# A change to a kernel

A Trainium2 kernel in raw Bass. Each change is traced through the code before it is run; then its result is given, and at the end why.

## The inputs

From the reference program:

~~~python
kernel_name = 'mk_adj_preln_d4_adj_512_2d96b9'
~~~

The reference program's inputs, by name, type and shape:

~~~text
x: float32 [3327, 512]
adj: int32 [3327, 3327]
L0_gnn_W_self: float32 [512, 512]
L0_gnn_b_self: float32 [512]
L0_gnn_W_nb: float32 [512, 512]
L0_gnn_b_nb: float32 [512]
L0_gnn_W_comb: float32 [1024, 512]
L0_gnn_b_comb: float32 [512]
L1_gnn_W: float32 [8, 512, 64]
L1_gnn_a: float32 [8, 128]
L2_gnn_W: float32 [4, 128, 128]
L2_gnn_a: float32 [4, 256]
L3_gnn_W: float32 [512, 512]
L3_gnn_a1: float32 [512]
L3_gnn_a2: float32 [512]
~~~

## The kernel

This version passes the check below. Parts that the changes do not touch are left out, as marked.

~~~python
import concourse.bass as bass
from concourse import mybir
from contextlib import ExitStack
N, D, P = 3327, 512, 128
NT = 26
LAST = N - (NT - 1) * P
NEG = -9000000000000000.0
HEADS = [1, 8, 4, 1]
FP32 = mybir.dt.float32
I32 = mybir.dt.int32
BF16 = mybir.dt.bfloat16
FP16 = mybir.dt.float16
U32 = mybir.dt.uint32
ALU = mybir.AluOpType
ACT = mybir.ActivationFunctionType
AX = mybir.AxisListType
NK = 16
LROW = 20
NSEG = 5
SEG = 666
PART = SEG + 8
HALF = 256
ROW = 2 * HALF + 8
WIDE = 2 * HALF + 16
LOW = -1e30
GUESS = float(0x5F3759DF - (1 << 30) - (1 << 22))
TILES_WITH = [26, 25, 21, 16, 11, 7, 4, 2, 1, 1, 1, 1, 1, 1, 1]
SLOTS = [sum(t < n for n in TILES_WITH) for t in range(NT)]
TOTAL = sum(SLOTS)
ORDER = [24, 23, 22] + [t for pair in zip([1, 2, 3, 0, 4, 5, 6, 7, 8, 9], [21, 20, 19, 18, 17, 16, 15, 14, 13, 12]) for t in pair] + [10, 11, 25]
FIRST = [sum(SLOTS[t] for t in ORDER[:s]) for s in range(NT + 1)]
NS = 32
PAIRS = {1: 0, 2: 0, 3: 0, 4: 1, 5: 1, 6: 2, 7: 2, 8: 2, 15: 4}
def units(l, t):
    pairs = PAIRS[SLOTS[t]] if l == 1 else 0
    return [(2 * k, 2) for k in range(pairs)] + [(k, 1) for k in range(2 * pairs, SLOTS[t])]
def units_ahead(l, s):
    return sum(len(units(i, t)) for i in range(1, l + 1) for t in (ORDER if i < l else ORDER[:s]))
class Signals(dict):
    def __init__(self, nc, ctx, prefix):
        super().__init__()
        self.nc, self.ctx, self.prefix = nc, ctx, prefix
    def __missing__(self, name):
        self[name] = self.ctx.enter_context(self.nc.semaphore(self.prefix + name))
        return self[name]
class Steps:
    def __init__(self, e, sem):
        self.e, self.sem, self.n = e, sem, 0
    def __call__(self, instruction):
        instruction.then_inc(self.sem, 1)
        self.n += 1
    def wait(self):
        if self.n:
            self.e.wait_ge(self.sem, self.n)
def rows(t):
    return min(P, N - t * P)
def pieces(t):
    return [(0, P)] if t < NT - 1 else [(0, 112), (112, LAST)]
def places():
    base, before, held, at = {}, {}, [None] * NS, 0
    for l in range(4):
        for s, t in enumerate(ORDER):
            if at + SLOTS[t] > NS:
                at = 0
            base[l, s] = at
            for k in range(SLOTS[t]):
                before[l, s, k] = held[at]
                held[at] = (l, s, k)
                at += 1
    return base, before
def dense(nc, ctx, g, dr):
    f, WE, st, ident = g["f"], g["WE"], g["small"], g["ident"]
    S = Signals(nc, ctx, "n_")
    ps, ps2 = g["psum"][:, 0, :], g["psum"][:, 1, :]
    brow, ones = g["brow"], g["ones"]
    hT = f(0, 4 * N).rearrange("p (k n) -> p k n", n=N)
    WH = f(13312, NT * D).rearrange("p (t o) -> p t o", o=D)
    base = 13312 * 2
    DB, U = f(base, N), f(base + 3328, N)
    ADJ = f(base + 6656, N).bitcast(I32)
    V = f(base + 9984, N)
    PT = f(base + 13312, NT * P).rearrange("p (t i) -> p t i", i=P)
    WDB = f(base + 13312, 4 * P).rearrange("p (k i) -> p k i", i=P)
    assert base + 13312 + NT * P <= g["arena_words"]
    XT, YT, VT, H, HT, BI = (f(base + D * k, D) for k in range(6))
    W = f(base + 3328, 4 * D).rearrange("p (k o) -> p k o", k=4)
# ... lines 87 to 89 left out
    def got(e, name):
        e.wait_ge(S[name], 1)
        e.sem_clear(S[name])
    def step(e, name, instruction):
        instruction.then_inc(S[name], 1)
        e.wait_ge(S[name], 1)
        e.sem_clear(S[name])
    def sync(e):
        def at(i):
            return bass.ds(nc.s_assert_within(i * P - ((i + 7) >> 5), 0, N - P, skip_runtime_bounds_check_because="i < 26"), P)
        def move(dst, src, **how):
            e.dma_start(dst, src, **how).then_inc(S["moved"], 16)
            e.wait_ge(S["moved"], 16)
            e.sem_clear(S["moved"])
        def add_rows(l, i):
            move(XT, (dr["x"] if l <= 1 else dr["XS"][l - 2])[at(i), :])
            if l:
                move(YT, dr["Y"][at(i), :])
            if l == 1:
                move(VT, dr["V"][at(i), :])
            e.sem_inc(S["vector_turn"], 1)
            if l:
                got(e, "sync_turn")
                move((dr["out"] if l == 4 else dr["XS"][l - 1])[at(i), :], XT)
                if l < 4:
                    e.sem_inc(S["vector_turn"], 1)
        for l in range(4):
            NH, F = HEADS[l], D // HEADS[l]
# ... lines 118 to 154 left out
    def tensor(e):
        def product(w, n):
            for k in range(4):
                last = e.matmul(ps[:, 0:n], HT[:, k * P:(k + 1) * P], w(k), start=k == 0, stop=k == 3)
            return last
        for l in range(4):
            NH, F = HEADS[l], D // HEADS[l]
# ... lines 162 to 194 left out
    def vector(e):
        def v(instruction):
            step(e, "v_step", instruction)
# ... lines 198 to 212 left out
        mean, scale, shift, hv, t = st[:, 6:7], st[:, 8:9], st[:, 9:10], st[:, 13:14], st[:, 14:15]
        for l in range(4):
            NH, F = HEADS[l], D // HEADS[l]
# ... lines 216 to 237 left out
            for h in range(NH):
# ... lines 239 to 245 left out
                with e.Fori(0, NT):
# ... lines 247 to 269 left out
                    got(e, "vector_turn")
                    e.tensor_scalar(V[:, 0:F], ps2[:, 0:F], st[:, 12:13], None, ALU.mult).then_inc(S["sync_turn"], 1)
        with e.Fori(0, NT):
            add_rows(4)
    def scalar(e):
        for l in range(4):
            with e.Fori(0, NT):
                if l == 3:
                    got(e, "scalar_turn")
                    e.activation(VT, VT, ACT.Exp).then_inc(S["vector_turn"], 1)
                got(e, "scalar_turn")
                e.activation(H, XT, ACT.Relu, bias=st[:, 9:10], scale=st[:, 8:9]).then_inc(S["tensor_turn"], 1)
            for h in range(HEADS[l] if l else 0):
                with e.Fori(0, NT):
                    got(e, "scalar_turn")
                    e.activation(U, U, ACT.Exp, bias=st[:, 11:12], accum_out=st[:, 10:11]).then_inc(S["vector_turn"], 1)
    def gpsimd(e):
        pass
    return dict(sync=sync, tensor=tensor, vector=vector, scalar=scalar, gpsimd=gpsimd)
def edges(nc, ctx, g, dr):
    f, psum = g["f"], g["psum"]
    ident, WE = g["ident"], g["WE"]
    S = Signals(nc, ctx, "s_")
    at = [0]
    def take(n, shape=None, dt=None):
        v = f(at[0], n)
        at[0] += n
        if dt is not None:
            v = v.bitcast(dt)
        return v if shape is None else v.rearrange(shape[0], **shape[1])
    by_tile = lambda n: ("p (t c) -> p t c", dict(t=NT))
    X = take(NT * D, ("p (t o) -> p t o", dict(o=D)))
    WLF = [take(4 * WIDE) for _ in range(2)]
    W0 = [w[:, 0:4 * D].rearrange("p (k o) -> p k o", k=4) for w in WLF]
    WL = [w.rearrange("p (k a o) -> p k a o", k=4, a=2) for w in WLF]
    R, LR = take(NT * LROW, by_tile(LROW)), take(NT * LROW, by_tile(LROW))
    IDX, IDP, NID = take(NT * NK, by_tile(NK), U32), take(NT * NK, by_tile(NK), U32), take(NT, None, U32)
    EMPTY, SHARE = (take(NT * NK, by_tile(NK)) for _ in range(2))
    SM = take(2 * NT * 8, ("p (a t h) -> p a t h", dict(a=2, h=8)))
    COUNT, DEG, RDEG, CAP = take(NT), take(NT), take(NT), take(NT)
    HS = take(4 * NT, ("p (k t) -> p k t", dict(k=4)))
    B3, ones16 = take(HALF, None, BF16), take(P // 2, None, BF16)
    UPPER = take(P)
    NCL = NK + 1
    CLASS = take(NCL)
    KIND, AHEAD, ONES = take(NCL * NT), take(NCL * NT + 1), take(NCL * NT)
    RANK, RANK8 = take(NT), take(NT * 8, ("p (t c) -> p t c", dict(c=8)))
    RANKI, TILEI, TILEF, ADDR = take(NT, None, I32), take(NT, None, I32), take(NT), take(NT, None, U32)
    PICK, COLUMN, CAND2, tmp16 = take(NSEG * 8, None, U32), take(NSEG * 8), take(NSEG * 8), take(NK)
    START, EIGHT = take(NSEG), take(4, None, FP16)
    ST6, MV = take(NT * 6, ("p (t c) -> p t c", dict(c=6))), take(NT * 2, ("p (t c) -> p t c", dict(c=2)))
    RS, NM, HV, TT = take(NT), take(NT), take(NT), take(NT)
    hsum, mrow, fl, LONE = take(4), take(ROW), take(5), take(NT - 1)
    small = [take(20) for _ in range(2)]
    H = take(D)
    HT = [take(D, ("p (k i) -> p k i", dict(k=4))) for _ in range(2)]
    WO = [take(WIDE) for _ in range(2)]
    VO = take(D)
    ring = at[0]
    GB = take(NS * WIDE, ("p (n o) -> p n o", dict(o=WIDE)))
    after = at[0]
    at[0] = ring
    S1, S2, PA, PB = (take(4 * D, ("p (k o) -> p k o", dict(k=4))) for _ in range(4))
    MARK = [take(NSEG * PART // 2, None, FP16) for _ in range(2)]
    AB = WO[1][:, 0:D]
    assert at[0] <= after
    at[0] = after
    ADJ = [take(NSEG * SEG) for _ in range(2)]
    assert at[0] <= g["arena_words"], at[0]
    at[0] = after
    XV = [take(2 * D) for _ in range(3)]
    E = [take(NK * 8) for _ in range(2)]
    most, rden = take(8), take(8)
    Y = [take(D) for _ in range(2)]
    assert at[0] <= g["arena_words"], at[0]
    p_t, p_small, p_bias = psum[:, 1, :], psum[:, 4, :], psum[:, 3, :]
    p_prep, p_own = [psum[:, 5, :], psum[:, 6, :]], [psum[:, 2, :], psum[:, 3, :]]
    p_before, p_count = psum[:, 0, 0:NCL * NT], psum[:, 7, 0:NCL * NT]
    p_num = [psum[:, 2, :], psum[:, 3, :], psum[:, 0, :]]
    p_wh, p_sc = psum[:, 6:8, 0:HALF + 8], psum[:, 5, 0:16]
    prep = [(1.7, ("turn", 0))] + [(3.5, ("mix", 0, k)) for k in range(4)] + [(3.5, ("bias", 0)), (1.7, ("turn", 1))]
    prep += [(3.5, ("mix", 1, k)) for k in range(4)] + [(4.4, ("bias", 1))]
    work = prep + [(1.95, ("own", t, which, part)) for t in range(NT) for which in range(2) for part in range(2)]
    total, spent = sum(w for w, _ in work), 0.0
    JOBS = [[] for _ in range(NT + 1)]
# ... lines 355 to 358 left out
    BANKS = [("turn", 0), ("mix", 0), ("turn", 1), ("mix", 1), ("turn", 3)]
    GROUPS = [(0, 5), (5, 13), (13, NT)]
    REDUCES = {7: (1, 0), 9: (1, 1), 12: (2, 0), 14: (2, 1), 18: (3, 0), 20: (3, 1)}
    NORMS = {2: 0, 5: 1, 8: 2}
    BASE, BEFORE = places()
    STEP_OF_LAST = ORDER.index(NT - 1)
    SETUP = dict(ident=2, xpad=3, mark=7, eight=8, start=9, id=11, upper=13, mrow=18, ones=19, we=20, ones16=21, classes=22, line=23,
                 sm=24, cap=24 + len(set(SLOTS)))
    def bank(kind, which, k):
        return 4 * BANKS.index((kind, which)) + k
    def wait_pieces(e, name, t, n):
        e.wait_ge(S[name + "_0"], 16 * n)
        if t == NT - 1:
            e.wait_ge(S[name + "_1"], 16)
    def start_pieces(e, name, t, dst, src):
        for q, (a, b) in enumerate(pieces(t)):
            e.dma_start(dst(a, b), src(a, b)).then_inc(S[f"{name}_{q}"], 16)
    def wait_gather(e, l, s):
        e.wait_ge(S[f"gather{s % 8}"], 16 * (l * sum(SLOTS[t] for t in ORDER[s % 8::8]) + sum(SLOTS[t] for t in ORDER[s % 8:s + 1:8])))
    def wait_used(e, l, s, k):
        n = FIRST[s] + k + 1
        if l == 0:
            e.wait_ge(S["added"], n)
        elif l < 3:
            e.wait_ge(S["summed"], units_ahead(l, s) + max(i for i, (first, _) in enumerate(units(l, ORDER[s])) if first <= k) + 1)
        else:
            e.wait_ge(S["blended"], n)
    def wait_num_read(e, l, s):
        if l < 3:
            e.wait_ge(S["x_new"], l * NT + s + 1)
        else:
            e.wait_ge(S["y"], s + 1)
    def wait_products(e, m):
        if m < NT:
            e.wait_ge(S["own_self"], m + 1)
        else:
            e.wait_ge(S["proj"], m - NT + 1)
    def wait_stored(e, l, s):
        e.wait_ge(S[f"stored{s % 2}"], 16 * (l * NT // 2 + s // 2 + 1))
        if s == STEP_OF_LAST:
            e.wait_ge(S["stored_end"], 16 * (l + 1))
    def halves(v):
        return v.rearrange("p (a o) -> p a o", a=2)
    def sync(e):
        def load_adj(t):
            if t >= 2:
                e.wait_ge(S["mark"], t - 1)
            if t == NT - 1:
                e.wait_ge(S["adjpad"], 1)
            buf = ADJ[t % 2].bitcast(I32)
            start_pieces(e, f"adj{t % 2}", t, lambda a, b: buf[a:b, 0:N], lambda a, b: dr["adj"][t * P + a:t * P + b, :])
        def load_x(k):
            a, b = GROUPS[k]
            b = min(b, NT - 1)
            e.dma_start(X[:, a:b, :], dr["x"][a * P:b * P, :].rearrange("(t p) o -> p t o", p=P)).then_inc(S[f"x{k}"], 16)
            if k == 2:
                e.wait_ge(S["setup"], SETUP["xpad"])
                t = NT - 1
                start_pieces(e, "xc", t, lambda a, b: X[a:b, t, :], lambda a, b: dr["x"][t * P + a:t * P + b, :])
        def keep_x(k):
            a, b = GROUPS[k]
            b = min(b, NT - 1)
            e.wait_ge(S[f"x{k}"], 16)
            e.dma_start(dr["XV"][a * P:b * P, D:2 * D].rearrange("(t p) o -> p t o", p=P), X[:, a:b, :]).then_inc(S["x_kept"], 16)
            if k == 2:
                t = NT - 1
                wait_pieces(e, "xc", t, 1)
                for a, b in pieces(t):
                    e.dma_start(dr["XV"][t * P + a:t * P + b, D:2 * D], X[a:b, t, :]).then_inc(S["x_kept"], 16)
# ... lines 428 to 458 left out
        for l in range(4):
# ... lines 460 to 480 left out
            elif l == 2:
                e.wait_ge(S["hsum"], 3)
                e.dma_start(dr["T"][3][N, 0:D].rearrange("(k p) -> p k", p=P), hsum, allow_slow_non_contiguous=True).then_inc(S["mean_out"], 16)
                e.dma_start(dr["T"][3][N:N + 1, D:ROW], mrow[0:1, HALF:HALF + 8]).then_inc(S["mean_out"], 16)
        for k in range(5):
# ... lines 486 to 488 left out
    def tensor(e):
        def prep_bank(n, fn):
            if n >= 2:
                e.wait_ge(S["bank_out"], n - 1)
            for c in range(3):
                fn(p_prep[n % 2], c)
            fn(p_prep[n % 2], 3).then_inc(S["bank_in"], 1)
        def turn(which):
            src = S2 if which == 3 else PA
            e.wait_ge(S["w3" if which == 3 else f"pa{which}"], 16)
            e.wait_ge(S["setup"], SETUP["ident"])
            for k in range(4):
                prep_bank(bank("turn", which, k),
                          lambda to, c: e.transpose(to[:, c * P:(c + 1) * P], src[:, c, k * P:(k + 1) * P], ident))
        def mix(which, k):
            w = (PB, S2)[which]
            e.wait_ge(S["bank_out"], bank("turn", which, 3) + 1)
            e.wait_ge(S[f"pb{which}"], 16)
            prep_bank(bank("mix", which, k),
                      lambda to, c: e.matmul(to, S1[:, c, k * P:(k + 1) * P], w[:, c, :], start=c == 0, stop=c == 3))
        def bias(which):
            w = (PB, S2)[which]
            e.wait_ge(S[f"bcol{which}"], 16)
            e.wait_ge(S[f"pb{which}"], 16)
            for c in range(4):
                last = e.matmul(p_bias[0:1, :], g["bcol"][:, c:c + 1], w[:, c, :], start=which == 0 and c == 0, stop=False)
            last.then_inc(S["bias_mm"], 1)
            if which:
                e.wait_ge(S["bcomb"], 16)
                e.wait_ge(S["setup"], SETUP["ones"])
                e.matmul(p_bias[0:1, :], g["ones"][0:1, 0:1], g["brow"][0:1, 1, :], start=False, stop=True).then_inc(S["bias_sum"], 1)
        def turn_rows(src, n, m):
            if m:
                e.wait_ge(S["ht"], 4 * m)
            for k in range(4):
                last = e.transpose(p_t[:, k * P:k * P + n], src[0:n, k * P:(k + 1) * P], ident[0:n, 0:n])
            last.then_inc(S["tr"], 1)
        def node_tr(t, m, src=None):
            e.wait_ge(S["h"], m + 1)
            turn_rows(H if src is None else src, rows(t), m)
        def own(t, which, part):
            n = rows(t)
            if t == 0 and which == part == 0:
                node_tr(0, 0)
            if part == 0:
                e.wait_ge(S["ht"], 4 * (t + 1))
                e.wait_ge(S["bank_out"], bank("mix", which, 3) + 1)
                if which:
                    e.wait_ge(S["b3"], 3 * 16)
                    e.wait_ge(S["setup"], SETUP["ones16"])
                elif t == 0:
                    e.wait_ge(S["bias_row"], 1)
                if t:
                    e.wait_ge(S[("own_row", "v_row")[which]], t)
            for k in (2 * part, 2 * part + 1):
                last = e.matmul(p_own[which][0:n, :], HT[t % 2][:, k, 0:n], W0[which][:, k, :], start=k == 0, stop=k == 3 and which == 0)
            if part and which == 0:
                last.then_inc(S["own_nb"], 1)
            if part and which:
                e.matmul(p_own[1][0:n, :], ones16[0:3, 0:n], B3[0:3, :], start=False, stop=True).then_inc(S["own_self"], 1)
            if (which, part) == (0, 0) and t + 1 < NT:
                node_tr(t + 1, t + 1)
        def do(job):
            if job[0] == "turn":
                turn(job[1])
            elif job[0] == "mix":
                mix(job[1], job[2])
            elif job[0] == "bias":
                bias(job[1])
            else:
                own(job[1], job[2], job[3])
# ... lines 560 to 562 left out
        e.wait_ge(S["kinds"], 1)
        e.wait_ge(S["setup"], SETUP["upper"])
        e.matmul(p_before, UPPER, KIND, start=True, stop=True)
        e.matmul(p_count, g["ones"], KIND, start=True, stop=True).then_inc(S["counts"], 1)
        for job in JOBS[NT]:
            do(job)
        def products(l, s, k):
            t, m = ORDER[s], (l + 1) * NT + s
            n, ht = rows(t), HT[m % 2]
            e.wait_ge(S["ht"], 4 * m + k + 1)
            if k == 0:
                if s == 0:
                    e.wait_ge(S[f"wl{l}"], 32)
                    e.wait_ge(S["we"], 2)
                if m == NT:
                    e.wait_ge(S["ranked"], 1)
                else:
                    e.wait_ge(S["scored_row"], m - NT)
            for a in range(2):
                last = e.matmul(p_wh[0:n, a, :], ht[:, k, 0:n], WL[l][:, k, a, :], start=k == 0, stop=k == 3)
            if k == 3:
                last.then_inc(S["proj"], 1)
        def scores_of(s):
            t, m = ORDER[s], 3 * NT + s
            n = rows(t)
            e.wait_ge(S["scored_row"], m - NT)
            for k in range(4):
                e.wait_ge(S["ht"], 4 * m + k + 1)
                last = e.matmul(p_sc[0:n, :], HT[m % 2][:, k, 0:n], WE[:, 2, k, :], start=k == 0, stop=k == 3)
            last.then_inc(S["proj"], 1)
        def sums(l, s, n):
            i, of = l * NT + s, units(l, ORDER[s])
            if n == 0:
                if l == 1 and s < 3:
                    e.wait_ge(S["v_row"], NT)
                    e.wait_ge(S["own_row"], NT)
                else:
                    wait_num_read(e, *(divmod(i - 3, NT) if s >= 3 else (l - 1, NT - 1)))
            e.wait_ge(S["weighed"], units_ahead(l, s) + n + 1)
            e.matmul(p_num[s % 3].rearrange("p (a o) -> p a o", a=2), ident, halves(GB[:, BASE[l, s] + of[n][0], :])[:, :, 0:HALF],
                     start=n == 0, stop=n == len(of) - 1).then_inc(S["summed"], 1)
        def mean(l):
            e.wait_ge(S["hsum"], l + 1)
            for a in range(2):
                for k in range(4):
                    last = e.matmul(p_t[0:1, a * HALF:(a + 1) * HALF], hsum[:, k:k + 1], WL[l][:, k, a, 0:HALF], start=k == 0, stop=k == 3)
            last.then_inc(S["mean"], 1)
            e.wait_ge(S["mrow"], l + 1)
        node_tr(ORDER[0], NT)
        for s in range(NT):
            for k in range(4):
                products(0, s, k)
                if s + 1 < NT and k == (1 if s == NT - 2 else 3):
                    node_tr(ORDER[s + 1], NT + s + 1)
        e.wait_ge(S["fl"], 1)
        e.matmul(p_small[:, 0:1], g["ones"], fl[:, 4:5], start=True, stop=True).then_inc(S["flag_mm"], 1)
        mean(0)
        for l in (1, 2):
            for r in range(1, NT + 4):
                if 0 <= r - 4 < NT:
                    node_tr(ORDER[r - 4], (l + 1) * NT + r - 4, None if l == 1 else WO[(r - 4) % 2])
                n = len(units(l, ORDER[r - 1])) if r - 1 < NT else 0
                for k in range(max(n, 4)):
# ... lines 626 to 633 left out
        for s, t in enumerate(ORDER):
            m, n = 4 * NT + s, rows(t)
            e.wait_ge(S["blended"], FIRST[s + 1])
            turn_rows(Y[s % 2], n, m)
            e.wait_ge(S["ht"], 4 * (m + 1))
            if s == 0:
                e.wait_ge(S["w_end"], 16)
# ... lines 641 to 647 left out
    def scalar(e):
        def turn(which):
            if which == 1:
                e.wait_ge(S["bank_in"], bank("mix", 0, 3) + 1)
            if which == 3:
                e.wait_ge(S["pw3"], 16)
                e.wait_ge(S["scored"], 4)
            for k in range(4):
                n = bank("turn", which, k)
                e.wait_ge(S["bank_in"], n + 1)
                e.activation(S1[:, k, :], p_prep[n % 2], ACT.Copy).then_inc(S["bank_out"], 1)
        def mix(which, k):
            n = bank("mix", which, k)
            e.wait_ge(S["bank_in"], n + 1)
            e.activation(W0[which][:, k, :], p_prep[n % 2], ACT.Copy).then_inc(S["bank_out"], 1)
        def bias(which):
            if which:
                e.wait_ge(S["bias_sum"], 1)
                e.activation(g["brow"][0:1, 0, :], p_bias[0:1, :], ACT.Copy).then_inc(S["bias_row"], 1)
        def node_h(to, t, m, scale, shift):
            n = rows(t)
            if m:
                e.wait_ge(S["tr"], m)
            e.activation(to[0:n, 0:D], X[0:n, t, :], ACT.Relu, bias=shift[0:n, :], scale=scale[0:n, :]).then_inc(S["h"], 1)
        def first_h(t):
            e.wait_ge(S["ln0"], [a <= t < b for a, b in GROUPS].index(True) + 1)
            node_h(H, t, t, RS[:, t:t + 1], NM[:, t:t + 1])
        def node_ht(t, m, summed=True):
            n = rows(t)
            ht = HT[m % 2]
            e.wait_ge(S["tr"], m + 1)
            if m >= 2:
                wait_products(e, m - 2)
            if not summed:
                e.activation(ht[:, :, 0:n], p_t.rearrange("p (k i) -> p k i", k=4)[:, :, 0:n], ACT.Copy).then_inc(S["ht"], 4)
                return
            for k in range(4):
                e.activation(ht[:, k, 0:n], p_t[:, k * P:k * P + n], ACT.Copy, accum_out=HS[:, k, t:t + 1]).then_inc(S["ht"], 1)
        def own(t, which, part):
            n = rows(t)
            if t == 0 and which == part == 0:
                first_h(0)
                node_ht(0, 0, False)
                first_h(1)
            if part and which == 0:
                e.wait_ge(S["own_nb"], t + 1)
                if t:
                    wait_pieces(e, "tout", t - 1, t)
                e.activation(WO[0][0:n, 0:D], p_own[0][0:n, :], ACT.Copy).then_inc(S["own_row"], 1)
            if part and which:
                e.wait_ge(S["own_self"], t + 1)
                if t:
                    wait_pieces(e, "vout", t - 1, t)
                e.activation(VO[0:n, :], p_own[1][0:n, :], ACT.Copy).then_inc(S["v_row"], 1)
            if (which, part) == (0, 0) and t + 1 < NT:
                node_ht(t + 1, t + 1, False)
                if t + 2 < NT:
                    first_h(t + 2)
        def mark(t):
            wait_pieces(e, f"adj{t % 2}", t, t // 2 + 1)
            if t >= 2:
                e.wait_ge(S["scan"], t - 1)
            else:
                e.wait_ge(S["setup"], SETUP["mark"])
            e.activation(MARK[t % 2].rearrange("p (s n) -> p s n", s=NSEG)[:, :, 0:SEG], ADJ[t % 2].bitcast(I32).rearrange("p (s n) -> p s n", s=NSEG),
                         ACT.Sign, accum_out=COUNT[:, t:t + 1]).then_inc(S["mark"], 1)
        mark(0)
        for t in range(NT + 1):
# ... lines 716 to 726 left out
        def exp(l, s):
            j, w = (l - 1) * NT + s, SLOTS[ORDER[s]] * HEADS[l]
            e.wait_ge(S["shifted"], j + 1)
            e.activation(E[j % 2][:, 0:w], E[j % 2][:, 0:w], ACT.Exp).then_inc(S["exp"], 1)
        def wait_row_free(l, s):
            if s >= 2:
                wait_stored(e, l, s - 2)
            elif l:
                wait_stored(e, l - 1, NT - 2 + s)
            else:
                wait_pieces(e, "tout", NT - 1, NT)
        def products_out(l, s):
            t = ORDER[s]
            n, buf = rows(t), WO[s % 2]
            wait_products(e, (l + 1) * NT + s)
            wait_row_free(l, s)
            e.activation(halves(buf)[0:n, :, :], p_wh[0:n, :, :], ACT.Copy).then_inc(S["row"], 1)
            e.activation(SM[0:n, (l + 1) % 2, t, :], p_wh[0:n, 1, HALF:HALF + 8], ACT.Copy).then_inc(S["scored_row"], 1)
        def scores_out(s):
            t = ORDER[s]
            n = rows(t)
            wait_products(e, 3 * NT + s)
            e.activation(SM[0:n, 1, t, :], p_sc[0:n, 8:16], ACT.Copy)
            e.activation(WO[s % 2][0:n, D:ROW], p_sc[0:n, 0:8], ACT.Copy).then_inc(S["scored_row"], 1)
        def new_h(l, s):
            m = (l + 1) * NT + s
            e.wait_ge(S["ln"], l * NT + s + 1)
            if l == 2:
                wait_row_free(l, s)
            node_h(WO[s % 2] if l == 2 else H, ORDER[s], m, small[m % 2][:, 8:9], small[m % 2][:, 9:10])
        def elu(s):
            e.wait_ge(S["summed"], units_ahead(2, s + 1))
            if s >= 2:
                e.wait_ge(S["x_new"], 2 * NT + s - 1)
            e.activation(Y[s % 2], p_num[s % 3], ACT.Relu, scale=-1.0).then_inc(S["below"], 1)
            e.wait_ge(S["below"], s + 1)
            e.activation(Y[s % 2], Y[s % 2], ACT.Exp, scale=-1.0).then_inc(S["elu"], 1)
        def mean_row(l):
            e.wait_ge(S["mean"], l + 1)
            if l:
                e.wait_ge(S["mean_out"], 16)
            else:
                e.wait_ge(S["zero"], 4 * 16)
            for a in range(2):
                last = e.activation(mrow[0:1, a * (HALF + 8):a * (HALF + 8) + HALF], p_t[0:1, a * HALF:(a + 1) * HALF], ACT.Copy)
            last.then_inc(S["mrow"], 1)
        wait_products(e, NT - 1)
        for l in range(2):
            for a in range(2):
                last = e.activation(WL[l][:, :, a, HALF:HALF + 8], WE[:, l, :, 8 * a:8 * a + 8], ACT.Copy)
            last.then_inc(S["we"], 1)
        for r in range(1, NT + 4):
            if 0 <= r - 3 < NT:
                products_out(0, r - 3)
            if 0 <= r - 2 < NT:
                node_ht(ORDER[r - 2], NT + r - 2)
            if r - 1 < NT:
                new_h(0, r - 1)
# ... lines 785 to 800 left out
            if l == 1:
                mean_row(1)
        for r in range(1, NT + 2):
            if r - 1 < NT:
                exp(3, r - 1)
            if 0 <= r - 2 < NT:
                node_ht(ORDER[r - 2], 4 * NT + r - 2, False)
    def gpsimd(e):
        setup = Steps(e, S["setup"])
        def memset(to, value):
            setup.wait()
            setup(e.memset(to, value))
        def identity_in(to, op):
            memset(to, 0.0 if op == ALU.not_equal else 1.0)
            fill, pattern, mult = (1.0, [[-1, P]], 1) if op == ALU.not_equal else (0.0, [[1, P]], -1)
            setup.wait()
            setup(e.affine_select(out=to, in_=to, compare_op=op, fill=fill, base=0, pattern=pattern, channel_multiplier=mult))
        def iota(to, pattern, base, mult):
            setup.wait()
            setup(e.iota(to, pattern=pattern, base=base, channel_multiplier=mult, allow_small_or_imprecise_dtypes=True))
        identity_in(ident, ALU.not_equal)
# ... lines 822 to 837 left out
        memset(ones16, 1.0)
        iota(CLASS, [[-1, NCL]], NK, 0)
        memset(ONES, 1.0)
        memset(SM.rearrange("p a t h -> p (a t h)"), 0.0)
        for n in sorted(set(SLOTS), reverse=True):
            memset(CAP[:, SLOTS.index(n):], float(n))
        assert setup.n == SETUP["cap"]
        e.wait_ge(S["bank_in"], bank("turn", 0, 3) + 1)
        e.dma_start(PA, dr["W_self"].rearrange("(k p) o -> p k o", p=P)).then_inc(S["pa1"], 16)
        e.dma_start(S2, dr["W_comb"][0:D, :].rearrange("(k p) o -> p k o", p=P)).then_inc(S["pb1"], 16)
        e.wait_ge(S["bias_mm"], 1)
        e.dma_start(g["bcol"], dr["b_self"].rearrange("(k p) -> p k", p=P), allow_slow_non_contiguous=True).then_inc(S["bcol1"], 16)
        whole, left = g["brow"][0:1, 0, :], g["brow"][0:1, 1, :]
        part = [AB[0:1, 0:HALF].bitcast(BF16), AB[0:1, HALF:D].bitcast(BF16), VO[0:1, 0:HALF].bitcast(BF16)]
# ... lines 852 to 863 left out
        def keep(which):
            src = W0[which] if which < 2 else S1
            e.dma_start(dr["PW"][which], src.rearrange("p k o -> p (k o)")).then_inc(S[f"pw{which}"], 16)
        def score_weights(l, s):
            NH, F = HEADS[l], D // HEADS[l]
# ... lines 869 to 875 left out
            else:
                e.wait_ge(S["b3"], 3 * 16)
            e.dma_start(AB.rearrange("p (h o) -> p h o", h=NH), src.broadcast_to([P, NH, F])).then_inc(S["ab"], 16)
            e.wait_ge(S["ab"], 16 * (n + 1))
            if n in (1, 3, 5):
# ... lines 881 to 927 left out
        def rows_of(l, s):
            t = ORDER[s]
            if s >= 8:
                wait_used(e, l, s - 8, SLOTS[ORDER[s - 8]] - 1)
            for k in range(SLOTS[t]):
                old = BEFORE[l, s, k]
                if old is not None:
                    wait_used(e, *old)
                e.indirect_dma_start(GB[:, BASE[l, s] + k, 0:ROW], None, dr["T"][l],
                                     bass.IndirectOffsetOnAxis(ap=(IDP if l else IDX)[:, t, k:k + 1], axis=0)).then_inc(S[f"gather{s % 8}"], 16)
# ... lines 938 to 948 left out
        for s, t in enumerate(ORDER):
# ... lines 950 to 952 left out
            e.indirect_dma_start(XV[s % 3], None, dr["XV"], bass.IndirectOffsetOnAxis(ap=NID[:, t:t + 1], axis=0),
                                 bounds_check=N - 1, oob_is_err=False).then_inc(S[f"xv{s % 3}"], 16)
        for l in (1, 2, 3):
            for s in (NT - 2, NT - 1, STEP_OF_LAST):
# ... lines 957 to 960 left out
            for s in range(NT + lag):
# ... lines 962 to 965 left out
                if l == 3 and s >= lag:
                    e.wait_ge(S["y"], s - lag + 1)
                    t = ORDER[s - lag]
                    e.indirect_dma_start(dr["out"], bass.IndirectOffsetOnAxis(ap=NID[:, t:t + 1], axis=0), X[:, t, :], None,
                                         bounds_check=N - 1, oob_is_err=False).then_inc(S["out"], 16)
    def vector(e):
        order = Steps(e, S["v_order"])
        def rsqrt(chain, y, var, hv, t, free=None):
            chain.wait()
            chain(e.tensor_scalar(hv, var, 1e-5, -0.5, ALU.add, ALU.mult))
            yield
            chain.wait()
            if free:
                e.wait_ge(S["h"], free)
            chain(e.tensor_scalar(y.bitcast(I32), hv.bitcast(I32), -0.5, GUESS, ALU.mult, ALU.add))
            yield
            for _ in range(3):
                chain.wait()
                chain(e.tensor_scalar(t, hv, y, y, ALU.mult, ALU.mult))
                yield
                chain.wait()
                chain(e.tensor_scalar(y, t, 1.5, y, ALU.add, ALU.mult))
                yield
        scan_step, norm_step = (Steps(e, S[n]) for n in ("scan_step", "norm_step"))
        def first_norm(k):
            a, b = GROUPS[k]
            y, var, mean, hv, t = RS[:, a:b], MV[:, a:b, 1], MV[:, a:b, 0], HV[:, a:b], TT[:, a:b]
            for u in range(a, b):
                norm_step(e.bn_stats(ST6[:, u, :], X[:, u, :]))
                yield
            norm_step.wait()
            for u in range(a, b):
                norm_step(e.bn_aggr(MV[:, u, :], ST6[:, u, :]))
                yield
            norm_step.wait()
            norm_step(e.tensor_scalar(hv, var, 1e-5, -0.5, ALU.add, ALU.mult))
            yield
            norm_step.wait()
            norm_step(e.tensor_scalar(y.bitcast(I32), hv.bitcast(I32), -0.5, GUESS, ALU.mult, ALU.add))
            yield
            for _ in range(3):
                norm_step.wait()
                norm_step(e.tensor_tensor(t, y, y, ALU.mult))
                yield
                norm_step.wait()
                norm_step(e.tensor_tensor(t, t, hv, ALU.mult))
                yield
                norm_step.wait()
                norm_step(e.scalar_tensor_tensor(y, t, 1.5, y, ALU.add, ALU.mult))
                yield
            norm_step.wait()
            e.scalar_tensor_tensor(NM[:, a:b], mean, -1.0, y, ALU.mult, ALU.mult).then_inc(S["ln0"], 1)
            yield
        def reduce(l, s):
            NH, F = HEADS[l], D // HEADS[l]
            e.wait_ge(S["scored"], 2 * (l - 1) + s + 1)
            e.tensor_reduce(WE[:, l - 1, :, 8 - 8 * s:8 - 8 * s + NH], S2.rearrange("p k (h o) -> p k h o", o=F),
                            AX.X, ALU.add).then_inc(S["reduced"], 1)
        def go(work, n=1):
            for _ in range(n):
                next(work, None)
# ... lines 1027 to 1067 left out
        place = Steps(e, S["place_step"])
# ... lines 1069 to 1112 left out
        place.wait()
        e.tensor_reduce(fl[:, 4:5], fl[:, 0:4], AX.X, ALU.max).then_inc(S["fl"], 1)
        ln, added, soft, blend = (Steps(e, S[n]) for n in ("ln_step", "added", "soft_step", "blended"))
        def norm(l, s):
            m = (l + 1) * NT + s
            st, x = small[m % 2], X[:, ORDER[s], :]
            e.wait_ge(S["x_new"], l * NT + s + 1)
            ln(e.bn_stats(st[:, 0:6], x))
            yield
            ln.wait()
            ln(e.bn_aggr(st[:, 6:8], st[:, 0:6]))
            yield
            yield from rsqrt(ln, st[:, 8:9], st[:, 7:8], st[:, 13:14], st[:, 14:15], m - 1)
            ln.wait()
            e.scalar_tensor_tensor(st[:, 9:10], st[:, 6:7], -1.0, st[:, 8:9], ALU.mult, ALU.mult).then_inc(S["ln"], 1)
            yield
        def mean_h(l):
            e.wait_ge(S["ht"], 4 * (l + 2) * NT)
            if l:
                e.wait_ge(S["mean"], l)
            place(e.tensor_reduce(hsum, HS, AX.X, ALU.add))
            place.wait()
            e.tensor_scalar(hsum, hsum, 1.0 / N, None, ALU.mult).then_inc(S["hsum"], 1)
        for r in range(NT + 1):
            nrm = norm(0, r - 1) if r else none
            if r < NT:
                t, base, y, xv = ORDER[r], BASE[0, r], Y[r % 2], XV[r % 3]
                wait_gather(e, 0, r)
                e.tensor_copy(IDP[:, t, 0:SLOTS[t]], GB[:, base:base + SLOTS[t], D]).then_inc(S["moved"], 1)
                go(nrm)
                e.wait_ge(S[f"xv{r % 3}"], 16 * (r // 3 + 1))
# ... lines 1144 to 1154 left out
        def weights_of(l, s):
            j, n, NH = (l - 1) * NT + s, SLOTS[ORDER[s]], HEADS[l]
            return j, n, NH, E[j % 2][:, 0:n * NH].rearrange("p (k h) -> p k h", h=NH)
# ... lines 1158 to 1178 left out
        def normalized(l, s):
            j, n, NH, u = weights_of(l, s)
            e.wait_ge(S["exp"], j + 1)
            soft(e.tensor_reduce(rden[:, 0:NH], u.rearrange("p k h -> p h k"), AX.X, ALU.add))
            yield
            soft.wait()
            soft(e.reciprocal(rden[:, 0:NH], rden[:, 0:NH]))
            yield
            soft.wait()
            e.tensor_tensor(u, u, rden[:, 0:NH].unsqueeze(1).broadcast_to([P, n, NH]), ALU.mult).then_inc(S["normalized"], 1)
            yield
# ... lines 1190 to 1192 left out
            def row(k):
                return halves(GB[:, BASE[l, s] + k, :])[:, :, 0:HALF]
            def weighed(k):
                both = row(k).rearrange("p a (h o) -> p a h o", o=D // NH)
                p = u[:, k, :].rearrange("p (a h) -> p a h", a=2).unsqueeze(3).broadcast_to([P, 2, NH // 2, D // NH])
                e.wait_ge(S["normalized"], j + 1)
                return e.tensor_tensor(both, both, p, ALU.mult)
# ... lines 1200 to 1277 left out
    return dict(sync=sync, tensor=tensor, vector=vector, scalar=scalar, gpsimd=gpsimd)
_W = {"W_self": "L0_gnn_W_self", "b_self": "L0_gnn_b_self", "W_nb": "L0_gnn_W_nb", "b_nb": "L0_gnn_b_nb",
      "W_comb": "L0_gnn_W_comb", "b_comb": "L0_gnn_b_comb", "W1": "L1_gnn_W", "a1": "L1_gnn_a",
      "W2": "L2_gnn_W", "a2": "L2_gnn_a", "W3": "L3_gnn_W", "a30": "L3_gnn_a1", "a31": "L3_gnn_a2"}
def program(nc, ins, out):
    dr = {k: ins[v] for k, v in _W.items()}
    dr.update(x=ins["x"], adj=ins["adj"], out=out)
    with ExitStack() as ctx:
        def scratch(name, shape):
            return nc.dram_tensor(name, shape, FP32, kind="Internal").ap()
# ... lines 1288 to 1299 left out
        arena = ctx.enter_context(nc.sbuf_tensor("arena", [P, words], FP32))
        misc = ctx.enter_context(nc.sbuf_tensor("misc", [P, 1536], FP32))
        flag = ctx.enter_context(nc.sbuf_tensor("flag", [P, 1], I32))
        psum = ctx.enter_context(nc.psum_tensor("psum", [P, 8, D], FP32))
        def f(o, n):
            return arena[:, o:o + n]
# ... lines 1306 to 1310 left out
        def run(name, programs):
            with nc.Block(name) as block:
                block.sync(programs["sync"])
                block.tensor(programs["tensor"])
                block.vector(programs["vector"])
                block.scalar(programs["scalar"])
                block.gpsimd(programs["gpsimd"])
# ... lines 1318 to 1320 left out
        def fallback(program):
            def emit(e):
                full = e.value_load(g["flag"][0:1, 0:1], min_val=0, max_val=1)
                with e.If(full == 1):
                    program(e)
            return emit
        run("dense", {name: fallback(program) for name, program in general.items()})
_INS = ["x", "adj", *_W.values()]
def kernel(**inputs):
# ... lines 1330 to 1335 left out
    for name in _INS:
        a = _np.ascontiguousarray(inputs[name])
        arrays[f"in_{name}"] = a
        args[name] = nc.dram_tensor(f"in_{name}", a.shape, _mybir.dt.from_np(a.dtype), kind="ExternalInput").ap()
    out = nc.dram_tensor("out_0", (N, D), _mybir.dt.float32, kind="ExternalOutput").ap()
# ... lines 1341 to 1344 left out
~~~

## The check

Each version is built for the chip and then run in the instruction-level simulator with its race detector on. The run must end, and the outputs must be finite and agree with the reference within bounds. A version can fail by a data race, a semaphore race, a deadlock, NaN or inf, wrong values, a read of memory that it has not written, or a refusal by the build. The simulator fills memory that was never written with NaN and refuses most reads of bytes that still belong to an earlier tile.

## Change 1, to the kernel above

~~~diff
--- before.py
+++ after.py
@@ -30,7 +30,7 @@
 ORDER = [24, 23, 22] + [t for pair in zip([1, 2, 3, 0, 4, 5, 6, 7, 8, 9], [21, 20, 19, 18, 17, 16, 15, 14, 13, 12]) for t in pair] + [10, 11, 25]
 FIRST = [sum(SLOTS[t] for t in ORDER[:s]) for s in range(NT + 1)]
 NS = 32
-PAIRS = {1: 0, 2: 0, 3: 0, 4: 1, 5: 1, 6: 2, 7: 2, 8: 2, 15: 4}
+PAIRS = {1: 0, 2: 0, 3: 1, 4: 2, 5: 2, 6: 3, 7: 3, 8: 4, 15: 7}
 def units(l, t):
     pairs = PAIRS[SLOTS[t]] if l == 1 else 0
     return [(2 * k, 2) for k in range(pairs)] + [(k, 1) for k in range(2 * pairs, SLOTS[t])]
@@ -307,7 +307,7 @@
     EMPTY, SHARE = (take(NT * NK, by_tile(NK)) for _ in range(2))
     SM = take(2 * NT * 8, ("p (a t h) -> p a t h", dict(a=2, h=8)))
     COUNT, DEG, RDEG, CAP = take(NT), take(NT), take(NT), take(NT)
-    HS = take(4 * NT, ("p (k t) -> p k t", dict(k=4)))
+    C15, ZERO = take(1), take(4)
     B3, ones16 = take(HALF, None, BF16), take(P // 2, None, BF16)
     UPPER = take(P)
     NCL = NK + 1
@@ -345,6 +345,7 @@
     p_t, p_small, p_bias = psum[:, 1, :], psum[:, 4, :], psum[:, 3, :]
     p_prep, p_own = [psum[:, 5, :], psum[:, 6, :]], [psum[:, 2, :], psum[:, 3, :]]
     p_before, p_count = psum[:, 0, 0:NCL * NT], psum[:, 7, 0:NCL * NT]
+    p_hs = psum[:, 4, 8:12]
     p_num = [psum[:, 2, :], psum[:, 3, :], psum[:, 0, :]]
     p_wh, p_sc = psum[:, 6:8, 0:HALF + 8], psum[:, 5, 0:16]
     prep = [(1.7, ("turn", 0))] + [(3.5, ("mix", 0, k)) for k in range(4)] + [(3.5, ("bias", 0)), (1.7, ("turn", 1))]
@@ -363,7 +364,7 @@
     BASE, BEFORE = places()
     STEP_OF_LAST = ORDER.index(NT - 1)
     SETUP = dict(ident=2, xpad=3, mark=7, eight=8, start=9, id=11, upper=13, mrow=18, ones=19, we=20, ones16=21, classes=22, line=23,
-                 sm=24, cap=24 + len(set(SLOTS)))
+                 sm=24, cap=24 + len(set(SLOTS)), c15=26 + len(set(SLOTS)))
     def bank(kind, which, k):
         return 4 * BANKS.index((kind, which)) + k
     def wait_pieces(e, name, t, n):
@@ -523,6 +524,14 @@
             for k in range(4):
                 last = e.transpose(p_t[:, k * P:k * P + n], src[0:n, k * P:(k + 1) * P], ident[0:n, 0:n])
             last.then_inc(S["tr"], 1)
+            if NT <= m < 4 * NT:
+                if m % NT == 0:
+                    e.matmul(p_hs, g["ones"][0:1, :], ZERO[0:1, :], start=True, stop=False)
+                for k in range(4):
+                    last = e.matmul(p_hs[:, k:k + 1], src[0:n, k * P:(k + 1) * P], g["ones"][0:n, 0:1], start=False, stop=False)
+                if m % NT == NT - 1:
+                    last = e.matmul(p_hs, g["ones"][0:1, :], ZERO[0:1, :], start=False, stop=True)
+                last.then_inc(S["hs"], 1)
         def node_tr(t, m, src=None):
             e.wait_ge(S["h"], m + 1)
             turn_rows(H if src is None else src, rows(t), m)
@@ -666,28 +675,26 @@
                 e.activation(g["brow"][0:1, 0, :], p_bias[0:1, :], ACT.Copy).then_inc(S["bias_row"], 1)
         def node_h(to, t, m, scale, shift):
             n = rows(t)
-            if m:
+            if m > NT:
+                e.wait_ge(S["hs"], m - NT)
+            elif m:
                 e.wait_ge(S["tr"], m)
             e.activation(to[0:n, 0:D], X[0:n, t, :], ACT.Relu, bias=shift[0:n, :], scale=scale[0:n, :]).then_inc(S["h"], 1)
         def first_h(t):
             e.wait_ge(S["ln0"], [a <= t < b for a, b in GROUPS].index(True) + 1)
             node_h(H, t, t, RS[:, t:t + 1], NM[:, t:t + 1])
-        def node_ht(t, m, summed=True):
+        def node_ht(t, m):
             n = rows(t)
             ht = HT[m % 2]
             e.wait_ge(S["tr"], m + 1)
             if m >= 2:
                 wait_products(e, m - 2)
-            if not summed:
-                e.activation(ht[:, :, 0:n], p_t.rearrange("p (k i) -> p k i", k=4)[:, :, 0:n], ACT.Copy).then_inc(S["ht"], 4)
-                return
-            for k in range(4):
-                e.activation(ht[:, k, 0:n], p_t[:, k * P:k * P + n], ACT.Copy, accum_out=HS[:, k, t:t + 1]).then_inc(S["ht"], 1)
+            e.activation(ht[:, :, 0:n], p_t.rearrange("p (k i) -> p k i", k=4)[:, :, 0:n], ACT.Copy).then_inc(S["ht"], 4)
         def own(t, which, part):
             n = rows(t)
             if t == 0 and which == part == 0:
                 first_h(0)
-                node_ht(0, 0, False)
+                node_ht(0, 0)
                 first_h(1)
             if part and which == 0:
                 e.wait_ge(S["own_nb"], t + 1)
@@ -700,7 +707,7 @@
                     wait_pieces(e, "vout", t - 1, t)
                 e.activation(VO[0:n, :], p_own[1][0:n, :], ACT.Copy).then_inc(S["v_row"], 1)
             if (which, part) == (0, 0) and t + 1 < NT:
-                node_ht(t + 1, t + 1, False)
+                node_ht(t + 1, t + 1)
                 if t + 2 < NT:
                     first_h(t + 2)
         def mark(t):
@@ -748,12 +755,26 @@
             wait_products(e, 3 * NT + s)
             e.activation(SM[0:n, 1, t, :], p_sc[0:n, 8:16], ACT.Copy)
             e.activation(WO[s % 2][0:n, D:ROW], p_sc[0:n, 0:8], ACT.Copy).then_inc(S["scored_row"], 1)
+        root = Steps(e, S["root_step"])
         def new_h(l, s):
             m = (l + 1) * NT + s
+            st = small[m % 2]
+            mean, y, shift, hv, t, minus = (st[:, c:c + 1] for c in (6, 8, 9, 13, 14, 16))
             e.wait_ge(S["ln"], l * NT + s + 1)
+            root(e.activation(minus, mean, ACT.Copy, scale=-1.0))
+            for _ in range(3):
+                root.wait()
+                root(e.activation(t, y, ACT.Identity, scale=y))
+                root.wait()
+                root(e.activation(t, t, ACT.Identity, bias=C15, scale=hv))
+                root.wait()
+                root(e.activation(y, t, ACT.Identity, scale=y))
+            root.wait()
+            root(e.activation(shift, minus, ACT.Identity, scale=y))
+            root.wait()
             if l == 2:
                 wait_row_free(l, s)
-            node_h(WO[s % 2] if l == 2 else H, ORDER[s], m, small[m % 2][:, 8:9], small[m % 2][:, 9:10])
+            node_h(WO[s % 2] if l == 2 else H, ORDER[s], m, y, shift)
         def elu(s):
             e.wait_ge(S["summed"], units_ahead(2, s + 1))
             if s >= 2:
@@ -775,6 +796,7 @@
             for a in range(2):
                 last = e.activation(WL[l][:, :, a, HALF:HALF + 8], WE[:, l, :, 8 * a:8 * a + 8], ACT.Copy)
             last.then_inc(S["we"], 1)
+        e.wait_ge(S["setup"], SETUP["c15"])
         for r in range(1, NT + 4):
             if 0 <= r - 3 < NT:
                 products_out(0, r - 3)
@@ -804,7 +826,7 @@
             if r - 1 < NT:
                 exp(3, r - 1)
             if 0 <= r - 2 < NT:
-                node_ht(ORDER[r - 2], 4 * NT + r - 2, False)
+                node_ht(ORDER[r - 2], 4 * NT + r - 2)
     def gpsimd(e):
         setup = Steps(e, S["setup"])
         def memset(to, value):
@@ -841,7 +863,9 @@
         memset(SM.rearrange("p a t h -> p (a t h)"), 0.0)
         for n in sorted(set(SLOTS), reverse=True):
             memset(CAP[:, SLOTS.index(n):], float(n))
-        assert setup.n == SETUP["cap"]
+        memset(ZERO, 0.0)
+        memset(C15, 1.5)
+        assert setup.n == SETUP["c15"]
         e.wait_ge(S["bank_in"], bank("turn", 0, 3) + 1)
         e.dma_start(PA, dr["W_self"].rearrange("(k p) o -> p k o", p=P)).then_inc(S["pa1"], 16)
         e.dma_start(S2, dr["W_comb"][0:D, :].rearrange("(k p) o -> p k o", p=P)).then_inc(S["pb1"], 16)
@@ -970,22 +994,6 @@
                                          bounds_check=N - 1, oob_is_err=False).then_inc(S["out"], 16)
     def vector(e):
         order = Steps(e, S["v_order"])
-        def rsqrt(chain, y, var, hv, t, free=None):
-            chain.wait()
-            chain(e.tensor_scalar(hv, var, 1e-5, -0.5, ALU.add, ALU.mult))
-            yield
-            chain.wait()
-            if free:
-                e.wait_ge(S["h"], free)
-            chain(e.tensor_scalar(y.bitcast(I32), hv.bitcast(I32), -0.5, GUESS, ALU.mult, ALU.add))
-            yield
-            for _ in range(3):
-                chain.wait()
-                chain(e.tensor_scalar(t, hv, y, y, ALU.mult, ALU.mult))
-                yield
-                chain.wait()
-                chain(e.tensor_scalar(y, t, 1.5, y, ALU.add, ALU.mult))
-                yield
         scan_step, norm_step = (Steps(e, S[n]) for n in ("scan_step", "norm_step"))
         def first_norm(k):
             a, b = GROUPS[k]
@@ -1120,19 +1128,20 @@
             ln(e.bn_stats(st[:, 0:6], x))
             yield
             ln.wait()
+            e.wait_ge(S["h"], m - 1)
             ln(e.bn_aggr(st[:, 6:8], st[:, 0:6]))
             yield
-            yield from rsqrt(ln, st[:, 8:9], st[:, 7:8], st[:, 13:14], st[:, 14:15], m - 1)
             ln.wait()
-            e.scalar_tensor_tensor(st[:, 9:10], st[:, 6:7], -1.0, st[:, 8:9], ALU.mult, ALU.mult).then_inc(S["ln"], 1)
+            ln(e.tensor_scalar(st[:, 13:14], st[:, 7:8], 1e-5, -0.5, ALU.add, ALU.mult))
+            yield
+            ln.wait()
+            e.tensor_scalar(st[:, 8:9].bitcast(I32), st[:, 13:14].bitcast(I32), -0.5, GUESS, ALU.mult, ALU.add).then_inc(S["ln"], 1)
             yield
         def mean_h(l):
-            e.wait_ge(S["ht"], 4 * (l + 2) * NT)
+            e.wait_ge(S["hs"], (l + 1) * NT)
             if l:
                 e.wait_ge(S["mean"], l)
-            place(e.tensor_reduce(hsum, HS, AX.X, ALU.add))
-            place.wait()
-            e.tensor_scalar(hsum, hsum, 1.0 / N, None, ALU.mult).then_inc(S["hsum"], 1)
+            e.tensor_scalar(hsum, p_hs, 1.0 / N, None, ALU.mult).then_inc(S["hsum"], 1)
         for r in range(NT + 1):
             nrm = norm(0, r - 1) if r else none
             if r < NT:
~~~

### Trace

1. The hunks, in order.
- `PAIRS` rises for slot counts 3, 4, 5, 6, 7, 8 and 15. It alters `units` for l == 1, and with it the counts of `weighed` and `summed`.
- `HS` (104 words) goes; `C15` (1 word) and `ZERO` (4 words) come.
- `p_hs = psum[:, 4, 8:12]` is new, in the bank of `p_small`.
- `SETUP` gains `c15`, two past `cap`.
- `turn_rows` adds column-sum matmuls into `p_hs` and semaphore `hs` for NT <= m < 4*NT.
- `node_h` waits on `hs` when m > NT. `node_ht` loses its summed form.
- `new_h` runs the Newton steps on the Scalar engine, chained by `root_step`. A scalar wait on `c15` is added.
- gpsimd gains two memsets.
- vector loses `rsqrt`. `norm` ends after the guess, and `mean_h` reads `p_hs`.

2. Do the pair counts index correctly? SLOTS by tile: t0 15, t1 8, t2-3 7, t4-6 6, t7-10 5, t11-15 4, t16-20 3, t21-24 2, t25 1. Every value is a key.
- 15 gives 7 pairs and one single (slot 14); 8 gives pairs at 0, 2, 4, 6 and no single; 3 gives (0,2),(2,1); 2 stays two singles.
- Each slot is covered exactly once, and `BASE` keeps the slots of a tile contiguous.
- `wait_used(e, 1, s, k)` takes the last unit with `first <= k`. For t1, k = 7 this is unit 3, so the count is `units_ahead + 4`, which is the unit holding slots 6 and 7.
- In `sums`, n runs to `len(of) - 1`, and 3 or 4 units stop correctly.
- The printed tensor loop runs `max(n, 4)`, so n = 3 is within it. The vector's `weigh` is left out; the passing table already had tiles with pairs, tile 4 for instance with two pairs and two singles. Whether that code needs a single cannot be read.

3. Space: 104 words are replaced by 5, so the arena shrinks. The 16-bit views still start on whole fp32 words. No limit is approached.

4. Are `ZERO` and `C15` written before use? `cap` is 24 + L with L the number of slot classes. `memset(ZERO)` makes 25 + L and `memset(C15)` makes 26 + L, equal to `c15`, so the assert holds.
- Scalar waits `SETUP["c15"]` before the loop that issues `new_h(0, 0)`.
- Tensor has no own wait for `ZERO`. Its first use, m = NT, follows `e.wait_ge(S["h"], m + 1)` = 27 in `node_tr`. The 27th `h` comes from `new_h(0, 0)`, after scalar's wait. `memset(C15)` itself waits for `ZERO`, so the chain closes. `ones` is set earlier on the same setup chain.

5. Are the new matmuls legal and right? For m = 26, the opener has lhsT `ones[0:1, :]` [1,128] and rhs `ZERO[0:1, :]` [1,4], giving [128,4] with start.
- Each column matmul has lhsT `src[0:n, 128k:128k+128]` and rhs `ones[0:n, 0:1]`, giving [128,1] at column k without start. The opener set the bits of columns 8 to 11 in all four quadrants, so these add; the Trainium skill's page on PSUM states that rule.
- The last trip, m = 51, t = 25, n = 127, adds the closing zero matmul and counts `hs` to 26. Partition p of column k is feature 128k + p, as `hsum[:, k:k + 1]` needs in `mean`.
- m = 78 reopens with start. For m >= 104 the block is skipped.

6. Can another start in bank 4 break an open sum? The printed user of `p_small` is the flag matmul. It is issued after the s loop, whose last `node_tr` (s = 24, m = 51) closes the group. Matmuls land in issue order, and start clears bits, not data. The sums of m = 26..51 survive.

7. Is the source held while summed? `tr` now fires before the sum matmuls read `src`.
- For m = 27, `node_h` waits `hs >= 1`, which is m = 26's last matmul. For m = 26 it waits `tr >= 26`; m = 25 has no sums.
- For m = 78, `hs >= 52` frees the last H. For layer 2, `WO[s % 2]` is rewritten by `new_h(2, s + 2)`, whose `hs` wait covers step s + 1.
- Layer 3 reads Y and has no sums.

8. The Newton chain: `ln` fires on the guess, which waits `ln_step` over bn_aggr and hv, so mean, hv and y have landed.
- Scalar: minus = -mean; then t = y*y, t = hv*t + 1.5, y = t*y three times, and shift = minus*y. Each operation waits the previous one through `root.wait()`. hv is -0.5(var + 1e-5), so t = 1.5 - 0.5(var + eps)y². The values match the removed `rsqrt`.
- Scale and bias are [P,1] SBUF operands, which the skill's ScalarE page allows. Column 16 lies inside `take(20)`.

9. Is `small` protected? At m, the vector waits `h >= m - 1` before bn_aggr, so `node_h(m - 2)`, same parity, has ended, and with it the reads of mean, hv, y and shift. bn_stats writes columns 0 to 5, which scalar never reads.
- Can the earlier wait form a cycle? `new_h(m - 2)` needs `ln` of m - 2, already issued on vector, and the sums of m - 3, which have no further waits of their own. No cycle appears.

10. Accesses to bank 4: `mean_h(0)` waits `hs >= 26`, then vector reads `p_hs`. The flag matmul on tensor waits only `fl` and comes after `products(0, 25)`. Do they collide?
- The columns are disjoint (0 against 8 to 11), so no byte is shared; the bank is. The skill's PSUM page makes simultaneous access to one bank and quadrant a collision.
- If vector copies the flag after `flag_mm` before calling `mean_h(0)`, its own queue and that wait order the two. Those vector lines are left out.
- Otherwise only time separates them. `hs` = 26 fires inside step 24, and the flag matmul follows the remaining products and the `ht` of step 25. The place remains open but narrow.

11. Reopening: tensor's `mean(0)` waits `hsum >= 1` before the l = 1 loop, so m = 52's opener follows the read by `mean_h(0)`. For m = 78, the place of `mean(1)` is left out; scalar's `mean_row(1)` stands after its layer-1 loop and suggests the same order. `hsum` itself is kept by the wait on `mean`.

12. `node_ht` now increments `ht` by 4 in one instruction. `products` waits `4*m + k + 1`, met by 4*m + 4, and the later `4 * (m + 1)` also. Nothing is lost.

13. Weighed: buffers, counts, values and operand forms close. The riskiest new access is the vector read of `p_hs` in the bank of `p_small`. `e.wait_ge(S["hs"], (l + 1) * NT)` orders it after the sums, and `mean(0)`'s wait on `hsum` orders it before the next group. The flag matmul beside it is the remaining doubt, a possible bank conflict and not a certain one. The forecast is a pass, with a data race as the alternative.

Verdict before the run: it passes the check (chance of passing: 64 in 100).

### Result

The version failed with a data race.

~~~text
PsumBankConflict: PSUM bank conflict (core 0): PE WRITE(psum) and the earlier DVE READ(psum) both use PSUM bank 4, partitions 0-31, and nothing orders them: the earlier instruction is DVE instruction #733 and engine PE is only synchronized with DVE instructions through #732.
Prior Instruction I-4994 : DVE TensorScalarPtr wait:S[s_hs]>=26 out=[dt.float32@arena_set+23378:[[51160, 128], [1, 4]]] in=[dt.float32@psum_set+2056:[[4096, 128], [1, 4]], 0.00030057108506161706] op0=AluOpType.mult reverse0=False op1=AluOpType.bypass reverse1=False apply_transpose=False is_tensor_scalar_addr=False is_scalar_tensor_tensor=False is_tensor_tensor_scan=False negate_second_output=False  update:S[s_hsum]++1
Current Instruction I-1766 :  PE Matmult wait:S[s_fl]>=1 out=[dt.float32@psum_set+2048:[[4096, 128], [1, 1]]] in=[dt.float32@arena_set+23906:[[51160, 128], [1, 1]], dt.float32@misc_set+128:[[1536, 128], [1, 128]]] start_tensor_calc=True stop_tensor_calc=True tile_size=(128, 128) tile_position=(0, 0)  update:S[s_flag_mm]++1
~~~

## Trying a fix

Step 10 found this fault. DVE #733, the `p_hs` read waiting `s_hs` >= 26, shares bank 4 with PE's flag matmul, which waits only `s_fl`; PE is synchronized through #732. That matmul must wait for the read's `s_hsum` increment.

~~~diff
--- before.py
+++ after.py
@@ -625,4 +625,5 @@
                     node_tr(ORDER[s + 1], NT + s + 1)
         e.wait_ge(S["fl"], 1)
+        e.wait_ge(S["hsum"], 1)
         e.matmul(p_small[:, 0:1], g["ones"], fl[:, 4:5], start=True, stop=True).then_inc(S["flag_mm"], 1)
         mean(0)
~~~

The increment of `hsum` sits on the reading instruction, so the flag matmul now follows it. The read ran before that matmul in the failing run, so it needs no `flag_mm` and no cycle arises. `mean(0)` already waited for the same count, and `mean_row(1)` orders the later reopening. The remaining risk is the left-out flag copy: if it comes late, the layer-1 sums can meet it in bank 4. Chance of passing: 77 in 100.

The patched version passed the check.

The run confirms that an `hsum` wait ahead of the flag matmul orders the pair; the patched version was not run on a chip. It cures the fault and gives up only the overlap of that matmul with the read. The forecast's "`mean_row(1)` orders the later reopening" rests in part on left-out lines. The feared meeting of a late flag copy with the layer-1 sums was not reported.

## Why change 1 failed

The deciding rule is in the message and in the Trainium skill's PSUM page: two engines on one bank and quadrant must be ordered, whatever the columns. In the passing kernel `mean_h` reduced `HS` in SBUF, so it made no PSUM read, and the flag matmul needed no order against it. That page says a real overlap raises an error and spoils data, so a run on the chip can go wrong when the timings meet. That was not run.

The trace in hindsight. Step 10 found the exact pair and then discounted it: "Otherwise only time separates them" and "open but narrow". Step 13 called it "a possible bank conflict and not a certain one". Both weighed likely timing, but the check asks whether anything orders the two.

Step 10 also left open a `flag_mm` wait on Vector ahead of the read. No printed line shows one, and the patched version rules it out: with the flag matmul waiting for the read, such a wait would have closed a deadlock.

Step 9 also errs. It says that the sums of m - 3 "have no further waits of their own", yet `turn_rows` puts them behind `e.wait_ge(S["ht"], 4 * m)`, and `node_tr` waits `h`. Neither run reported a deadlock, but that reason was false.

To carry over. When a change moves a value from SBUF into a PSUM bank that another product already uses, list every instruction of each engine on that bank, and require that semaphore waits, direct or through other instructions, order each cross-engine pair that shares a 32-partition quadrant of it, even at disjoint columns. A pair that only time separates is a fault.
